# Planning constants moved into the integer metadata load, one remaining constants load, a new moving operand for the TensorE warm-up, and a reordered VectorE hand-over between the layers

A Trainium2 kernel in raw Bass, reviewed for correctness before it was run.

## The reference

~~~python
import numpy as np
import jax
import jax.numpy as jnp
def _softmax(x, axis=-1):
    return jax.nn.softmax(x, axis=axis)
def _gelu(x):
    return jax.nn.gelu(x, approximate=True)
def _silu(x):
    return jax.nn.silu(x)
def _sigmoid(x):
    return jax.nn.sigmoid(x)
def _layernorm(x, axis=-1, eps=1e-05):
    m = jnp.mean(x, axis=axis, keepdims=True)
    v = jnp.var(x, axis=axis, keepdims=True)
    return (x - m) / jnp.sqrt(v + eps)
def _scatter_add(tgt, idx, src, axis=0):
    return tgt.at[idx].add(src)
def _segment_sum(src, seg, n):
    return jax.ops.segment_sum(src, seg, n)
kernel_name = 'mk_cond_resid_d2_seqx_r8_b74d69'
def setup_inputs(seed: int=0):
    np.random.seed(seed)
    _w = jnp.asarray
    def _rec_inputs():
        import jax
        import jax.numpy as jnp
        _rk = jax.random.key(seed)
        x = -7.109e-05 + 0.9999 * jax.random.normal(jax.random.fold_in(_rk, 1), (64, 32, 512), jnp.float32)
        _lenS = 32 - jax.random.randint(jax.random.fold_in(_rk, 7), (64,), 0, max(1, 32 // 4) + 1, jnp.int32)
        _lenS2 = 32 - jax.random.randint(jax.random.fold_in(_rk, 8), (64,), 0, max(1, 32 // 4) + 1, jnp.int32)
        itok_B_0_15 = jax.random.randint(jax.random.fold_in(_rk, 11), (64,), 0, 16, jnp.int32)
        itok_B_0_23 = jax.random.randint(jax.random.fold_in(_rk, 12), (64,), 0, 24, jnp.int32)
        return (x, itok_B_0_15, itok_B_0_23)
    x, itok_B_0_15, itok_B_0_23 = _rec_inputs()
    def _L0_cond_setup():
        import jax, jax.numpy as jnp
        import numpy as np
        MAX_LORAS = 16
        IN, OUT = (512, 512)
        B, S = (8, 256)
        key = jax.random.key(seed)
        k1, k2, k3 = jax.random.split(key, 3)
        x = jax.random.normal(k1, (B, S, IN), dtype=jnp.float32)
        adapter_ids = jax.random.randint(k2, (B,), 0, MAX_LORAS)
        weight = jax.random.normal(k3, (MAX_LORAS, OUT, IN), dtype=jnp.float32) * 0.02
        return {'x': x, 'adapter_ids': adapter_ids, 'weight': weight}
    _L0_cond_all = _L0_cond_setup()
    _L0_cond_in = {k: v for k, v in _L0_cond_all.items() if k in ('weight',)}
    del _L0_cond_all
    def _L1_cond_setup():
        import jax, jax.numpy as jnp
        import numpy as np
        R = 16
        ALPHA = 32
        SCALING = ALPHA / R
        SLOTS = 32
        IN_F = 512
        OUT_F = 512
        B, T = (8, 128)
        key = jax.random.key(seed)
        k1, k2, k3, k4, k5, k6 = jax.random.split(key, 6)
        x = jax.random.normal(k1, (B, T, IN_F), dtype=jnp.float32)
        adapter_mapping = jax.random.randint(k2, (B,), 0, SLOTS, dtype=jnp.int32)
        W = jax.random.normal(k3, (OUT_F, IN_F), dtype=jnp.float32) * 0.02
        b = jax.random.normal(k4, (OUT_F,), dtype=jnp.float32) * 0.02
        lora_As = jax.random.normal(k5, (SLOTS, IN_F, R), dtype=jnp.float32) * 0.02
        lora_Bs = jax.random.normal(k6, (SLOTS, R, OUT_F), dtype=jnp.float32) * 0.02
        return {'x': x, 'adapter_mapping': adapter_mapping, 'W': W, 'b': b, 'lora_As': lora_As, 'lora_Bs': lora_Bs}
    _L1_cond_all = _L1_cond_setup()
    _L1_cond_in = {k: v for k, v in _L1_cond_all.items() if k in ('W', 'b', 'lora_As', 'lora_Bs')}
    del _L1_cond_all
    return {'x': x, 'itok_B_0_15': itok_B_0_15, 'itok_B_0_23': itok_B_0_23, 'L0_cond_weight': _L0_cond_in['weight'], 'L1_cond_W': _L1_cond_in['W'], 'L1_cond_b': _L1_cond_in['b'], 'L1_cond_lora_As': _L1_cond_in['lora_As'], 'L1_cond_lora_Bs': _L1_cond_in['lora_Bs']}
def reference(x, itok_B_0_15, itok_B_0_23, L0_cond_weight, L1_cond_W, L1_cond_b, L1_cond_lora_As, L1_cond_lora_Bs):
    import jax
    import jax.numpy as jnp
    def _L0_cond_ref(x, adapter_ids, weight):
        import jax, jax.numpy as jnp
        import numpy as np
        MAX_LORAS = 16
        IN, OUT = (512, 512)
        B, S = (8, 256)
        w = weight[adapter_ids]
        return jnp.einsum('bsi,boi->bso', x, w)
    def _L1_cond_ref(x, adapter_mapping, W, b, lora_As, lora_Bs):
        import jax, jax.numpy as jnp
        import numpy as np
        R = 16
        ALPHA = 32
        SCALING = ALPHA / R
        SLOTS = 32
        IN_F = 512
        OUT_F = 512
        B, T = (8, 128)
        base_out = jnp.einsum('bti,oi->bto', x, W) + b
        A = lora_As[adapter_mapping]
        Bm = lora_Bs[adapter_mapping]
        lora_h = jnp.einsum('bti,bir->btr', x, A)
        lora_out = jnp.einsum('btr,bro->bto', lora_h, Bm)
        return base_out + lora_out * SCALING
    x = x + _L0_cond_ref(x, itok_B_0_15, L0_cond_weight)
    x = x + _L1_cond_ref(x, itok_B_0_23, L1_cond_W, L1_cond_b, L1_cond_lora_As, L1_cond_lora_Bs)
    return x
_drawn_inputs = setup_inputs
def setup_inputs(seed=0):
    import zlib
    import numpy as np
    out = dict(_drawn_inputs(seed))
    spreads = {}
    factors = {'L1_cond_b': 3.658}
    for name, (base, spread) in spreads.items():
        noise = np.random.default_rng([zlib.crc32(name.encode()), seed]).standard_normal(out[name].shape)
        drawn = base * np.exp(spread * noise) if base else spread * noise
        out[name] = jnp.asarray(drawn.astype(out[name].dtype))
    for name, factor in factors.items():
        out[name] = (out[name] * factor).astype(out[name].dtype)
    return out
~~~

## The kernel before

This version passed the check below.

~~~python
import concourse.bass as bass
from concourse import mybir
from contextlib import ExitStack
B, T, D = 64, 32, 512
NA, SLOTS, R = 16, 32, 16
SCALING = 2.0
P = 128
C = D // P
G = P // T
MAXU = NA + (B - NA) // G
TABU = MAXU + 3
NSLOT = G * TABU
TILES = B // G
PAIRS = TILES // 2
NW = 4
RANKS = B + G
LT, IOTA, K4, B32, P32, P16, ODD, EVEN, ONE, MASK, IDENT = 0, 64, 192, 208, 240, 241, 242, 243, 244, 308, 564
NCONST = IDENT + P
PLAN_ONEHOT, PLAN_ALL = 2, 24
T_VISIT, T_RANK, T_ADAPTER, T_UNITS, T_VISITS, T_FIRST = 0, 32, 64, 88, 89, 90
NV = 20
def two_adapter_layers(nc, x, meta, weights, w1, bias, lora_a, lora_b, consts, out):
    f32, f32r, i32 = mybir.dt.float32, mybir.dt.float32r, mybir.dt.int32
    ALU, ACT, AX = mybir.AluOpType, mybir.ActivationFunctionType, mybir.AxisListType
    ctx = ExitStack()
    with ctx:
        def sb(name, shape, dt=f32):
            return ctx.enter_context(nc.sbuf_tensor(name, shape, dt))
        def bank(name):
            return ctx.enter_context(nc.psum_tensor(name, [P, 512], f32))
        def sem(name):
            return ctx.enter_context(nc.semaphore(name))
        cst = sb("cst", [P, NCONST])
        ident = cst[:, IDENT:IDENT + P]
        mt = sb("mt", [B, 66], i32)
        mf = sb("mf", [B, 66])
        same = sb("same", [B, B])
        within = sb("within", [B, 1])
        onehot = sb("onehot", [B, NA])
        below = sb("below", [B, NA])
        count = sb("count", [B, NA])
        fours = sb("fours", [B, NA, NA])
        units_of = sb("units_of", [B, NA])
        used = sb("used", [B, NA])
        prod = sb("prod", [B, 3, NA])
        before = sb("before", [B, 3])
        of_visit = sb("of_visit", [B, NV])
        leads = sb("leads", [B, 1])
        n_visits = sb("n_visits", [B, 1])
        n_units = sb("n_units", [B, 1])
        first = sb("first", [1, 1])
        slot_rank = sb("slot_rank", [B, 2])
        rank_m = sb("rank_m", [B, 1])
        place = sb("place", [B, NSLOT + B])
        m16 = sb("m16", [B, 32])
        table = sb("table", [1, 96], i32)
        rows = sb("rows", [P, TABU + TILES], i32)
        odd_part = sb("odd_part", [P, PAIRS])
        even_part = sb("even_part", [P, PAIRS])
        lora_rows = sb("lora_rows", [P, PAIRS], i32)
        w_raw = sb("w_raw", [P, NW, C, D])
        w_hi = sb("w_hi", [P, 2, C, D], f32r)
        w_lo = sb("w_lo", [P, 2, C, D], f32r)
        w1_raw = sb("w1_raw", [P, C, D])
        w1_hi = sb("w1_hi", [P, C, D], f32r)
        w1_lo = sb("w1_lo", [P, C, D], f32r)
        x_tok = sb("x_tok", [P, 4, D])
        xT_hi = sb("xT_hi", [P, 2, D], f32r)
        xT_lo = sb("xT_lo", [P, 2, D], f32r)
        y_tok = sb("y_tok", [P, 2, D])
        x1T = sb("x1T", [P, C, RANKS * T])
        x1_hi = sb("x1_hi", [P, 2, C, 2 * P], f32r)
        x1_lo = sb("x1_lo", [P, 2, C, 2 * P], f32r)
        a_raw = sb("a_raw", [P, 2, D])
        b_raw = sb("b_raw", [P, 2, D])
        a_hi = sb("a_hi", [P, D], f32r)
        a_lo = sb("a_lo", [P, D], f32r)
        b_hi = sb("b_hi", [P, D], f32r)
        b_lo = sb("b_lo", [P, D], f32r)
        h_own = sb("h_own", [P, 2 * P])
        h_hi = sb("h_hi", [P, 2 * P], f32r)
        h_lo = sb("h_lo", [P, 2 * P], f32r)
        bias_sb = sb("bias_sb", [P, D])
        o_tok = sb("o_tok", [P, 4, D])
        Y = [bank("Y0"), bank("Y1")]
        YT = [bank("YT0"), bank("YT1")]
        XT = [bank("XT0"), bank("XT1")]
        Hb = bank("Hb")
        S = bank("S")
        counts_ps = S[0:B, 0:NA]
        table_ps = S[0:1, 32:32 + 96]
        rows_ps = S[:, 128:128 + TABU + TILES]
        lora_ps = Hb[:, 0:2 * PAIRS]
        s_cst, s_ident, s_meta = sem("s_cst"), sem("s_ident"), sem("s_meta")
        s_w1, s_bias = sem("s_w1"), sem("s_bias")
        w_in = [sem(f"w_in{k}") for k in range(NW)]
        x_in = [sem(f"x_in{k}") for k in range(4)]
        a_in = [sem(f"a_in{k}") for k in range(2)]
        b_in = [sem(f"b_in{k}") for k in range(2)]
        o_out = [sem(f"o_out{k}") for k in range(4)]
        s_plan = sem("s_plan")
        first_ready = sem("first_ready")
        counts_ready = sem("counts_ready")
        tables_ps_ready = sem("tables_ps_ready")
        table_ready = sem("table_ready")
        lora_rows_ready = sem("lora_rows_ready")
        x_turned, x_hi_ready, x_lo_ready = sem("x_turned"), sem("x_hi_ready"), sem("x_lo_ready")
        w_here = sem("w_here")
        w_hi01_ready, w_hi23_ready = sem("w_hi01_ready"), sem("w_hi23_ready")
        w_lo01_ready, w_lo23_ready = sem("w_lo01_ready"), sem("w_lo23_ready")
        mm_half, mm_done, y_ready, y_turned, x1_ready = sem("mm_half"), sem("mm_done"), sem("y_ready"), sem("y_turned"), sem("x1_ready")
        w1_diag, w1_hi_ready, w1_lo_ready = sem("w1_diag"), sem("w1_hi_ready"), sem("w1_lo_ready")
        x1_hi_ready, x1_lo_ready = sem("x1_hi_ready"), sem("x1_lo_ready")
        a_turned, a_hi_ready, a_lo_ready = sem("a_turned"), sem("a_hi_ready"), sem("a_lo_ready")
        b_hi_ready, b_lo_ready = sem("b_hi_ready"), sem("b_lo_ready")
        h_done, h_own_ready, h_hi_ready, h_lo_ready = sem("h_done"), sem("h_own_ready"), sem("h_hi_ready"), sem("h_lo_ready")
        tile_done, o_free = sem("tile_done"), sem("o_free")
        o_ready = [sem("o_ready0"), sem("o_ready1")]
        row_at = sb("row_at", [P, 4], i32)
        row_copied, row_seen = sem("row_copied"), sem("row_seen")
        block = ctx.enter_context(nc.Block())
        def all_units(eng, unit, after_first=None):
            n = eng.value_load(table[0:1, T_UNITS:T_UNITS + 1], min_val=NA, max_val=MAXU)
            ran = eng.alloc_register(f"ran_{eng.engine.name}")
            last_k = eng.alloc_register(f"last_k_{eng.engine.name}")
            unit(0, 0)
            if after_first:
                after_first()
            unit(1, 1)
            with eng.Fori(2, n, 4) as v:
                unit(v, 2)
                unit(v + 1, 3)
                eng.reg_mov(ran, v + 2)
                eng.reg_mov(last_k, 2)
                with eng.If(v + 2 < n):
                    unit(v + 2, 0)
                    unit(v + 3, 1)
                    eng.reg_mov(ran, v + 4)
                    eng.reg_mov(last_k, 0)
            return eng.snap(ran, min_val=NA, max_val=MAXU), eng.snap(last_k, min_val=0, max_val=2)
        raw_flat = w_raw[:, :, :, :].rearrange("p n c d -> p (n c d)")
        hi_flat = w_hi[:, :, :, :].rearrange("p n c d -> p (n c d)")
        lo_flat = w_lo[:, :, :, :].rearrange("p n c d -> p (n c d)")
        class Visit:
            def __init__(self, eng):
                self.eng = eng
                self.seen, self.step, self.raw, self.half = [
                    eng.alloc_register(f"{what}_{eng.engine.name}") for what in ("seen", "step", "raw", "half")]
            def first(self):
                self.eng.reg_mov(self.seen, 1)
            def look_at(self, u):
                eng = self.eng
                before_u = eng.snap(self.seen, min_val=1, max_val=NA)
                seen = eng.value_load(table[0:1, bass.ds(T_VISIT + u, 1)], min_val=1, max_val=NA)
                eng.reg_mov(self.step, seen - before_u)
                eng.reg_mov(self.raw, C * D * ((seen + (NW - 1)) & (NW - 1)))
                eng.reg_mov(self.half, C * D * ((seen + 1) & 1))
                eng.reg_mov(self.seen, seen)
            def if_new(self, split):
                eng = self.eng
                with eng.If(eng.snap(self.step, min_val=-NA, max_val=NA) > 0):
                    split(eng.snap(self.seen, min_val=1, max_val=NA),
                          eng.snap(self.raw, min_val=0, max_val=C * D * (NW - 1)),
                          eng.snap(self.half, min_val=0, max_val=C * D))
        def all_pairs(eng, pair):
            with eng.Fori(0, PAIRS // 2 - 1) as half:
                g = 2 * half
                pair(g, 0, False)
                pair(g + 1, 1, False)
            pair(PAIRS - 2, 0, False)
            pair(PAIRS - 1, 1, True)
        @block.sync
        def _(sp):
            sp.dma_start(mt[:, :], meta).then_inc(s_meta, 16)
            sp.dma_start(cst[:, MASK:NCONST], consts[:, MASK:NCONST]).then_inc(s_ident, 16)
            sp.dma_start(w1_raw[:, :, :], w1).then_inc(s_w1, 16)
            def adapter_in(j, k, column):
                a = sp.value_load(table[0:1, bass.ds(column, 1)], min_val=0, max_val=NA - 1)
                if not isinstance(j, int):
                    sp.wait_ge(w_lo01_ready, j - 2)
                    sp.wait_ge(w_lo23_ready, j - 2)
                sp.dma_start(w_raw[:, k, :, :], weights[bass.ds(a, 1), :, :, :]).then_inc(w_in[k], 16)
            def report(j, k):
                sp.wait_ge(w_in[k], 4 * (j - k) + 16)
                sp.sem_inc(w_here, 1)
            sp.wait_ge(first_ready, 1)
            adapter_in(0, 0, T_FIRST)
            sp.wait_ge(table_ready, 6)
            n = sp.value_load(table[0:1, T_VISITS:T_VISITS + 1], min_val=1, max_val=NA)
            for j in range(1, NW):
                adapter_in(j, j, T_ADAPTER + j)
                report(j - 1, j - 1)
            issued1, issued3 = sp.alloc_register("issued1"), sp.alloc_register("issued3")
            sp.reg_mov(issued1, 16)
            sp.reg_mov(issued3, 16)
            with sp.If(n > NW):
                with sp.Fori(4, n, 4) as v:
                    adapter_in(v, 0, T_ADAPTER + v)
                    report(v - 1, 3)
                    adapter_in(v + 1, 1, T_ADAPTER + v + 1)
                    report(v, 0)
                    sp.reg_mov(issued1, 4 * v + 16)
                    with sp.If(v + 2 < n):
                        adapter_in(v + 2, 2, T_ADAPTER + v + 2)
                        report(v + 1, 1)
                        adapter_in(v + 3, 3, T_ADAPTER + v + 3)
                        report(v + 2, 2)
                        sp.reg_mov(issued3, 4 * v + 16)
            all1, all3 = sp.snap(issued1), sp.snap(issued3)
            sp.wait_ge(w_in[1], all1)
            sp.wait_ge(w_in[3], all3)
            sp.sem_inc(w_here, 1)
            sp.dma_start(bias_sb[:, :], bias).then_inc(s_bias, 16)
        @block.gpsimd
        def _(pool):
            def gather_x(u, k):
                if not isinstance(u, int) or u >= 4:
                    pool.wait_ge(y_ready, u - 3)
                if isinstance(u, int):
                    at = rows[:, u:u + 1]
                else:
                    pool.tensor_copy(row_at[:, k:k + 1], rows[:, bass.ds(u, 1)]).then_inc(row_copied, 1)
                    pool.wait_ge(row_copied, u - 3)
                    pool.sem_inc(row_seen, 1)
                    at = row_at[:, k:k + 1]
                pool.indirect_dma_start(x_tok[:, k, :], None, x, bass.IndirectOffsetOnAxis(ap=at, axis=0))\
                    .then_inc(x_in[k], 16)
            def gather_lora(g):
                for raw, rows_of, landed in ((a_raw, lora_a, a_in), (b_raw, lora_b, b_in)):
                    pool.indirect_dma_start(raw[:, g % 2, :], None, rows_of,
                                            bass.IndirectOffsetOnAxis(ap=lora_rows[:, g:g + 1], axis=0))\
                        .then_inc(landed[g % 2], 16)
            pool.sem_inc(o_free, 4)
            pool.sem_inc(row_copied, 1)
            pool.wait_ge(s_w1, 16)
            pool.wait_ge(s_ident, 16)
            for c in range(C):
                block_c = w1_raw[:, c, P * c:P * c + P]
                pool.tensor_tensor(block_c, block_c, ident, ALU.add).then_inc(w1_diag, 1)
            pool.wait_ge(table_ready, 1)
            for u in range(3):
                gather_x(u, u)
            pool.wait_ge(table_ready, 6)
            visit = Visit(pool)
            visit.first()
            def split(seen, raw, half):
                pool.wait_ge(w_hi23_ready, seen)
                pool.tensor_tensor(lo_flat[:, bass.ds(half + 2 * D, 2 * D)], raw_flat[:, bass.ds(raw + 2 * D, 2 * D)],
                                   hi_flat[:, bass.ds(half + 2 * D, 2 * D)], ALU.subtract).then_inc(w_lo23_ready, 1)
            def unit(u, k):
                if isinstance(u, int) and u == 0:
                    split(1, 0, 0)
                else:
                    visit.if_new(split)
                visit.look_at(u + 1)
                gather_x(u + 3, (k + 3) % 4)
            n = pool.value_load(table[0:1, T_UNITS:T_UNITS + 1], min_val=NA, max_val=MAXU)
            unit(0, 0)
            unit(1, 1)
            pool.wait_ge(lora_rows_ready, 1)
            gather_lora(0)
            with pool.Fori(2, n, 4) as v:
                unit(v, 2)
                unit(v + 1, 3)
                with pool.If(v + 2 < n):
                    unit(v + 2, 0)
                    unit(v + 3, 1)
            gather_lora(1)
            for g in range(PAIRS):
                if g + 2 < PAIRS:
                    pool.wait_ge(a_turned, g + 1)
                    pool.wait_ge(b_hi_ready, g + 1)
                    pool.wait_ge(b_lo_ready, g + 1)
                    gather_lora(g + 2)
                for s in range(2):
                    t = 2 * g + s
                    pool.wait_ge(o_ready[s], g + 2)
                    pool.indirect_dma_start(out, bass.IndirectOffsetOnAxis(ap=rows[:, TABU + t:TABU + t + 1], axis=0),
                                            o_tok[:, t % 4, :], None).then_inc(o_out[t % 4], 16)
                    if t >= 2:
                        pool.wait_ge(o_out[(t - 2) % 4], 16 * ((t - 2) // 4 + 1))
                        pool.sem_inc(o_free, 1)
            for k in range(4):
                pool.wait_ge(o_out[k], 16 * TILES // 4)
        @block.scalar
        def _(act):
            act.dma_start(cst[:, 0:MASK], consts[:, 0:MASK]).then_inc(s_cst, 16)
            act.sem_inc(x1_ready, 1)
            act.wait_ge(w1_diag, C)
            act.activation(w1_hi[:, :, :], w1_raw[:, :, :], ACT.Copy).then_inc(w1_hi_ready, 1)
            def rank_of(u):
                return act.value_load(table[0:1, bass.ds(T_RANK + u, 1)], min_val=0, max_val=B)
            def take_x1(u, k, r):
                act.wait_ge(y_turned, u + 1)
                act.wait_ge(x1_ready, u + 1)
                act.activation(x1T[:, :, bass.ds(T * r, P)], YT[k % 2][:, :].rearrange("p (c t) -> p c t", c=C),
                               ACT.Copy).then_inc(x1_ready, 1)
            visit = Visit(act)
            visit.first()
            def unit(u, k):
                q = k % 2
                late = k >= 2 or not isinstance(u, int)
                def split(seen, raw, half):
                    act.wait_ge(w_here, seen)
                    if late:
                        act.wait_ge(mm_half, u - 1)
                    act.activation(hi_flat[:, bass.ds(half, 2 * D)], raw_flat[:, bass.ds(raw, 2 * D)], ACT.Copy)\
                        .then_inc(w_hi01_ready, 1)
                    if late:
                        act.wait_ge(mm_done, u - 1)
                    act.activation(hi_flat[:, bass.ds(half + 2 * D, 2 * D)], raw_flat[:, bass.ds(raw + 2 * D, 2 * D)],
                                   ACT.Copy).then_inc(w_hi23_ready, 1)
                if isinstance(u, int) and u == 0:
                    split(1, 0, 0)
                else:
                    visit.if_new(split)
                if not isinstance(u, int):
                    r = rank_of(u - 2)
                if late:
                    act.wait_ge(mm_done, u - 1)
                act.wait_ge(x_turned, u + 1)
                act.activation(xT_hi[:, q, :], XT[q][:, :], ACT.Copy).then_inc(x_hi_ready, 1)
                visit.look_at(u + 1)
                if not isinstance(u, int):
                    take_x1(u - 2, k, r)
            act.wait_ge(table_ready, 6)
            n, _ = all_units(act, unit)
            def round_a(g):
                act.wait_ge(a_turned, g + 1)
                act.wait_ge(h_done, g + 1)
                act.activation(a_hi[:, :], S[:, :], ACT.Copy).then_inc(a_hi_ready, 1)
            def round_b(g, k):
                act.wait_ge(b_in[k], 8 * (g - k) + 16)
                act.wait_ge(tile_done, 2 * g + 1)
                act.activation(b_hi[:, :], b_raw[:, k, :], ACT.Copy).then_inc(b_hi_ready, 1)
            act.wait_ge(x1_ready, n - 1)
            act.activation(x1_hi[:, 0, :, :], x1T[:, :, 0:2 * P], ACT.Copy).then_inc(x1_hi_ready, 1)
            take_x1(n - 2, 0, rank_of(n - 2))
            round_b(0, 0)
            round_a(0)
            take_x1(n - 1, 1, rank_of(n - 1))
            act.wait_ge(x1_ready, n + 1)
            def pair(g, k, last):
                act.wait_ge(tile_done, 2 * g + 1)
                if not last:
                    act.activation(x1_hi[:, 1 - k, :, :], x1T[:, :, bass.ds(2 * P * (g + 1), 2 * P)], ACT.Copy)\
                        .then_inc(x1_hi_ready, 1)
                act.wait_ge(h_own_ready, g + 1)
                act.activation(h_hi[:, :], h_own[:, :], ACT.Copy).then_inc(h_hi_ready, 1)
                if not last:
                    round_a(g + 1)
                    round_b(g + 1, 1 - k)
            all_pairs(act, pair)
        @block.tensor
        def _(pe):
            pe.sem_inc(tile_done, 1)
            pe.sem_inc(h_done, 1)
            pe.wait_ge(s_cst, 16)
            pe.wait_ge(s_ident, 16)
            pe.wait_ge(s_plan, PLAN_ONEHOT)
            pe.matmul(counts_ps, cst[0:B, ONE:ONE + B], onehot[:, :], start=True, stop=True).then_inc(counts_ready, 1)
            pe.wait_ge(s_plan, PLAN_ALL)
            pe.matmul(table_ps[:, T_VISIT:T_VISIT + TABU], before[:, 2:3], place[:, 0:NSLOT:G], start=True, stop=True)
            pe.matmul(table_ps[:, T_ADAPTER:T_ADAPTER + NV], mf[:, 64:65], of_visit[:, :], start=True, stop=True)
            pe.matmul(table_ps[:, T_RANK:T_RANK + TABU], rank_m[:, :], place[:, 0:NSLOT:G], start=True, stop=True)
            for j in range(G):
                mm = pe.matmul(rows_ps[T * j:T * j + T, :], cst[0:B, B32:B32 + T], place[:, j:NSLOT + B:G],
                               start=True, stop=True)
            mm.then_inc(tables_ps_ready, 1)
            for j in range(G):
                for e in range(2):
                    mm = pe.matmul(lora_ps[T * j:T * j + T, PAIRS * e:PAIRS * (e + 1)], m16[:, :],
                                   place[:, NSLOT + 2 * j + e:NSLOT + B:8], start=True, stop=True)
            mm.then_inc(tables_ps_ready, 1)
            def turn_x(u, k):
                pe.wait_ge(x_in[k], 4 * (u - k) + 16)
                if k >= 2 or not isinstance(u, int):
                    pe.wait_ge(x_lo_ready, u - 1)
                for c in range(C):
                    mm = pe.transpose(XT[k % 2][:, P * c:P * c + P], x_tok[:, k, P * c:P * c + P], ident)
                mm.then_inc(x_turned, 1)
            def turn_y(u, k):
                q = k % 2
                pe.wait_ge(y_ready, u + 1)
                if k >= 2 or not isinstance(u, int):
                    pe.wait_ge(x1_ready, u)
                for c in range(C):
                    mm = pe.transpose(YT[q][:, P * c:P * c + P], y_tok[:, q, P * c:P * c + P], ident)
                mm.then_inc(y_turned, 1)
            seen_pe = pe.alloc_register("seen_pe")
            def products(u, k, seen, half):
                q = k % 2
                for c in range(C):
                    if c == 0:
                        pe.wait_ge(w_lo01_ready, seen)
                        pe.wait_ge(x_lo_ready, u + 1)
                    if c == 1:
                        turn_x(u + 1, (k + 1) % 4)
                    if c == 2:
                        if not (isinstance(u, int) and u == 0):
                            turn_y(u - 1, (k - 1) % 4)
                        pe.wait_ge(w_lo23_ready, seen)
                    if c == 3:
                        next_seen = pe.value_load(table[0:1, bass.ds(T_VISIT + u + 1, 1)], min_val=1, max_val=NA)
                        pe.reg_mov(seen_pe, next_seen)
                    xc = slice(P * c, P * c + P)
                    pe.matmul(Y[q][:, :], xT_hi[:, q, xc], w_hi[:, half, c, :], start=(c == 0), stop=False)
                    pe.matmul(Y[q][:, :], xT_hi[:, q, xc], w_lo[:, half, c, :], start=False, stop=False)
                    mm = pe.matmul(Y[q][:, :], xT_lo[:, q, xc], w_hi[:, half, c, :], start=False, stop=(c == C - 1))
                    if c == 1:
                        mm.then_inc(mm_half, 1)
                mm.then_inc(mm_done, 1)
            def unit(u, k):
                if isinstance(u, int) and u == 0:
                    products(u, k, 1, 0)
                    return
                seen = pe.snap(seen_pe, min_val=1, max_val=NA)
                with pe.If((seen & 1) > 0):
                    products(u, k, seen, 0)
                with pe.Else():
                    products(u, k, seen, 1)
            def turn_a(g, k):
                pe.wait_ge(a_in[k], 8 * (g - k) + 16)
                for c in range(C):
                    mm = pe.transpose(S[:, P * c:P * c + P], a_raw[:, k, P * c:P * c + P], ident)
                mm.then_inc(a_turned, 1)
            def keep_warm(times):
                for _ in range(times):
                    pe.matmul(XT[1][:, :], ident, cst[:, 0:512], start=True, stop=True)
            keep_warm(2)
            turn_x(0, 0)
            keep_warm(1)
            pe.wait_ge(table_ready, 6)
            n, _ = all_units(pe, unit)
            pe.wait_ge(lora_rows_ready, 1)
            turn_a(0, 0)
            turn_y(n - 1, 1)
            pe.wait_ge(w1_lo_ready, 1)
            def base(s, k, chunks):
                ts = slice(P * s, P * s + P)
                for c in chunks:
                    pe.matmul(Y[s][:, :], x1_hi[:, k, c, ts], w1_hi[:, c, :], start=(c == 0), stop=False)
                    pe.matmul(Y[s][:, :], x1_hi[:, k, c, ts], w1_lo[:, c, :], start=False, stop=False)
                    pe.matmul(Y[s][:, :], x1_lo[:, k, c, ts], w1_hi[:, c, :], start=False, stop=False)
            def adapted(s):
                ts = slice(P * s, P * s + P)
                pe.matmul(Y[s][:, :], h_hi[:, ts], b_hi[:, :], start=False, stop=False)
                pe.matmul(Y[s][:, :], h_hi[:, ts], b_lo[:, :], start=False, stop=False)
                pe.matmul(Y[s][:, :], h_lo[:, ts], b_hi[:, :], start=False, stop=True).then_inc(tile_done, 1)
            def pair(g, k, last):
                pe.wait_ge(x1_lo_ready, g + 1)
                pe.wait_ge(o_ready[0], g + 1)
                base(0, k, range(C))
                pe.wait_ge(a_lo_ready, g + 2)
                for c in range(C):
                    ac = slice(P * c, P * c + P)
                    pe.matmul(Hb[:, 0:2 * P], a_hi[:, ac], x1_hi[:, k, c, :], start=(c == 0), stop=False)
                    pe.matmul(Hb[:, 0:2 * P], a_hi[:, ac], x1_lo[:, k, c, :], start=False, stop=False)
                    mm = pe.matmul(Hb[:, 0:2 * P], a_lo[:, ac], x1_hi[:, k, c, :], start=False, stop=(c == C - 1))
                mm.then_inc(h_done, 1)
                if not last:
                    turn_a(g + 1, 1 - k)
                pe.wait_ge(o_ready[1], g + 1)
                base(1, k, range(C - 1))
                pe.wait_ge(h_lo_ready, g + 2)
                pe.wait_ge(b_lo_ready, g + 1)
                adapted(0)
                base(1, k, range(C - 1, C))
                adapted(1)
            all_pairs(pe, pair)
        @block.vector
        def _(dve):
            steps = [0]
            def step(ins):
                steps[0] += 1
                ins.then_inc(s_plan, 1)
            def settle():
                dve.wait_ge(s_plan, steps[0])
            for credited in (a_lo_ready, h_lo_ready, o_ready[0], o_ready[1]):
                dve.sem_inc(credited, 1)
            iota = cst[0:B, IOTA:IOTA + P]
            dve.wait_ge(s_meta, 16)
            step(dve.tensor_copy(mf[:, :], mt[:, :]))
            settle()
            dve.wait_ge(s_cst, 16)
            step(dve.tensor_scalar(onehot[:, :], iota[:, 0:NA], mf[:, 64:65], None, ALU.is_equal))
            assert steps[0] == PLAN_ONEHOT
            step(dve.tensor_reduce(first[:, :], mf[0:1, 0:B], AX.X, ALU.min))
            step(dve.scalar_tensor_tensor(same[:, :], mf[:, 0:B], mf[:, 64:65], cst[0:B, LT:LT + B],
                                          ALU.is_equal, ALU.mult))
            step(dve.tensor_scalar(below[:, :], iota[:, 0:NA], mf[:, 64:65], None, ALU.is_lt))
            settle()
            dve.tensor_copy(table[:, T_FIRST:T_FIRST + 1], first[:, :]).then_inc(first_ready, 1)
            dve.wait_ge(counts_ready, 1)
            step(dve.tensor_copy(count[:, :], counts_ps))
            settle()
            step(dve.tensor_tensor(fours[:, :, :], count[:, :].unsqueeze(2).to_broadcast([B, NA, NA]),
                                   cst[0:B, K4:K4 + NA].unsqueeze(1).to_broadcast([B, NA, NA]), ALU.is_gt))
            step(dve.tensor_reduce(within[:, :], same[:, :], AX.X, ALU.add))
            step(dve.tensor_tensor(prod[:, 1, :], count[:, :], below[:, :], ALU.mult))
            step(dve.tensor_scalar(used[:, :], count[:, :], 0.0, None, ALU.is_gt))
            settle()
            step(dve.tensor_reduce(units_of[:, :], fours[:, :, :], AX.X, ALU.add))
            settle()
            step(dve.tensor_tensor(prod[:, 0, :], units_of[:, :], below[:, :], ALU.mult))
            step(dve.tensor_tensor(prod[:, 2, :], used[:, :], below[:, :], ALU.mult))
            step(dve.tensor_reduce(n_visits[:, :], used[:, :], AX.X, ALU.add))
            step(dve.tensor_reduce(n_units[:, :], units_of[:, :], AX.X, ALU.add))
            settle()
            step(dve.tensor_reduce(before[:, :], prod[:, :, :], AX.X, ALU.add))
            step(dve.tensor_scalar(leads[:, :], within[:, :], 0.0, None, ALU.is_equal))
            settle()
            step(dve.scalar_tensor_tensor(slot_rank[:, 0:1], before[:, 0:1], float(G), within[:, :], ALU.mult, ALU.add))
            step(dve.tensor_tensor(slot_rank[:, 1:2], before[:, 1:2], within[:, :], ALU.add))
            settle()
            step(dve.tensor_scalar(place[:, 0:NSLOT], iota[:, 0:NSLOT], slot_rank[:, 0:1], None, ALU.is_equal))
            step(dve.tensor_scalar(place[:, NSLOT:NSLOT + B], iota[:, 0:B], slot_rank[:, 1:2], None, ALU.is_equal))
            step(dve.tensor_scalar(rank_m[:, :], slot_rank[:, 1:2], float(-B), None, ALU.add))
            step(dve.tensor_scalar(of_visit[:, :], iota[:, 0:NV], before[:, 2:3], leads[:, :], ALU.is_equal, ALU.mult))
            step(dve.tensor_scalar(m16[:, :], cst[0:B, ONE:ONE + 32], mf[:, 65:66], float(R), ALU.mult, ALU.mult))
            assert steps[0] == PLAN_ALL
            dve.wait_ge(tables_ps_ready, 1)
            dve.tensor_scalar(rows[:, :], rows_ps, cst[:, P32:P32 + 1], None, ALU.add).then_inc(table_ready, 1)
            dve.tensor_copy(table[:, T_ADAPTER:T_ADAPTER + NV], table_ps[:, T_ADAPTER:T_ADAPTER + NV]).then_inc(table_ready, 1)
            dve.tensor_scalar(table[:, T_VISIT:T_VISIT + TABU], table_ps[:, T_VISIT:T_VISIT + TABU], 1.0, None,
                              ALU.add).then_inc(table_ready, 1)
            dve.tensor_copy(table[:, T_UNITS:T_UNITS + 1], n_units[0:1, :]).then_inc(table_ready, 1)
            dve.tensor_copy(table[:, T_VISITS:T_VISITS + 1], n_visits[0:1, :]).then_inc(table_ready, 1)
            dve.tensor_scalar(table[:, T_RANK:T_RANK + TABU], table_ps[:, T_RANK:T_RANK + TABU], float(B), None,
                              ALU.add).then_inc(table_ready, 1)
            dve.wait_ge(tables_ps_ready, 2)
            dve.tensor_scalar(odd_part[:, :], lora_ps[:, PAIRS:2 * PAIRS], cst[:, ODD:ODD + 1], cst[:, P16:P16 + 1],
                              ALU.mult, ALU.add).then_inc(s_plan, 1)
            dve.tensor_scalar(even_part[:, :], lora_ps[:, 0:PAIRS], cst[:, EVEN:EVEN + 1], None, ALU.mult)\
                .then_inc(s_plan, 1)
            dve.wait_ge(s_plan, PLAN_ALL + 2)
            dve.tensor_tensor(lora_rows[:, :], even_part[:, :], odd_part[:, :], ALU.add).then_inc(lora_rows_ready, 1)
            def add_x(u, q, x_of_u):
                dve.wait_ge(mm_done, u + 1)
                dve.tensor_tensor(y_tok[:, q, :], Y[q][:, :], x_of_u, ALU.add).then_inc(y_ready, 1)
            visit = Visit(dve)
            visit.first()
            def split(seen, raw, half):
                dve.wait_ge(w_hi01_ready, seen)
                dve.tensor_tensor(lo_flat[:, bass.ds(half, 2 * D)], raw_flat[:, bass.ds(raw, 2 * D)],
                                  hi_flat[:, bass.ds(half, 2 * D)], ALU.subtract).then_inc(w_lo01_ready, 1)
            def unit(u, k):
                q = k % 2
                if not isinstance(u, int):
                    add_x(u - 2, q, x_tok[:, (k - 2) % 4, :])
                if isinstance(u, int) and u == 0:
                    split(1, 0, 0)
                else:
                    visit.if_new(split)
                visit.look_at(u + 1)
                dve.wait_ge(x_hi_ready, u + 1)
                dve.tensor_tensor(xT_lo[:, q, :], XT[q][:, :], xT_hi[:, q, :], ALU.subtract).then_inc(x_lo_ready, 1)
            def split_w1():
                dve.wait_ge(w1_hi_ready, 1)
                dve.tensor_tensor(w1_lo[:, :, :], w1_raw[:, :, :], w1_hi[:, :, :], ALU.subtract).then_inc(w1_lo_ready, 1)
            n, k = all_units(dve, unit, after_first=split_w1)
            x_flat = x_tok[:, :, :].rearrange("p k d -> p (k d)")
            add_x(n - 2, 0, x_flat[:, bass.ds(D * k, D)])
            dve.wait_ge(x1_hi_ready, 1)
            dve.tensor_tensor(x1_lo[:, 0, :, :], x1T[:, :, 0:2 * P], x1_hi[:, 0, :, :], ALU.subtract).then_inc(x1_lo_ready, 1)
            dve.wait_ge(b_hi_ready, 1)
            dve.tensor_tensor(b_lo[:, :], b_raw[:, 0, :], b_hi[:, :], ALU.subtract).then_inc(b_lo_ready, 1)
            add_x(n - 1, 1, x_flat[:, bass.ds(D * (k + 1), D)])
            dve.wait_ge(a_hi_ready, 1)
            dve.tensor_tensor(a_lo[:, :], S[:, :], a_hi[:, :], ALU.subtract).then_inc(a_lo_ready, 1)
            dve.wait_ge(s_bias, 16)
            def pair(g, k, last):
                if not last:
                    dve.wait_ge(x1_hi_ready, g + 2)
                    dve.tensor_tensor(x1_lo[:, 1 - k, :, :], x1T[:, :, bass.ds(2 * P * (g + 1), 2 * P)],
                                      x1_hi[:, 1 - k, :, :], ALU.subtract).then_inc(x1_lo_ready, 1)
                dve.wait_ge(h_done, g + 2)
                dve.wait_ge(h_lo_ready, g + 1)
                dve.tensor_tensor(h_own[:, :], Hb[:, 0:2 * P], cst[:, MASK:MASK + 2 * P], ALU.mult).then_inc(h_own_ready, 1)
                dve.wait_ge(h_hi_ready, g + 1)
                dve.tensor_tensor(h_lo[:, :], h_own[:, :], h_hi[:, :], ALU.subtract).then_inc(h_lo_ready, 1)
                if not last:
                    dve.wait_ge(a_hi_ready, g + 2)
                    dve.tensor_tensor(a_lo[:, :], S[:, :], a_hi[:, :], ALU.subtract).then_inc(a_lo_ready, 1)
                for s in range(2):
                    slot = 2 * k + s
                    dve.wait_ge(tile_done, 2 * g + s + 2)
                    dve.wait_ge(o_free, 2 * g + s + 1)
                    dve.tensor_tensor(o_tok[:, slot, :], Y[s][:, :], bias_sb[:, :], ALU.add).then_inc(o_ready[s], 1)
                if not last:
                    dve.wait_ge(b_hi_ready, g + 2)
                    dve.tensor_tensor(b_lo[:, :], b_raw[:, 1 - k, :], b_hi[:, :], ALU.subtract).then_inc(b_lo_ready, 1)
            all_pairs(dve, pair)
def constants():
    import numpy as np
    p = np.arange(P)
    c = np.zeros((P, NCONST), np.float32)
    b = np.arange(B)
    c[:B, LT:LT + B] = b[None, :] < b[:, None]
    c[:, IOTA:IOTA + P] = p[None, :]
    c[:, K4:K4 + NA] = G * np.arange(NA)
    c[:, B32:B32 + T] = T * p[:, None]
    c[:, P32], c[:, P16] = p % T, p % R
    c[:, ODD], c[:, EVEN] = p // R % 2, 1 - p // R % 2
    c[:, ONE:ONE + B] = 1
    c[:, MASK:MASK + 2 * P] = SCALING * (p[:, None] // R == np.arange(2 * P)[None, :] // T)
    c[:, IDENT:IDENT + P] = np.eye(P)
    return c
def kernel(x, itok_B_0_15, itok_B_0_23, L0_cond_weight, L1_cond_W, L1_cond_b, L1_cond_lora_As, L1_cond_lora_Bs):
    import numpy as np
    import concourse.bacc as bacc
    from concourse.bass_utils import run_bass_kernel_spmd
    ids, ms = np.asarray(itok_B_0_15), np.asarray(itok_B_0_23)
    turned = np.asarray(L0_cond_weight).transpose(0, 2, 1).reshape(NA, C, P, D).transpose(0, 2, 1, 3)
    arrays = {
        "x": np.ascontiguousarray(x).reshape(B * T, D),
        "meta": np.concatenate([np.broadcast_to(ids[None, :], (B, B)), ids[:, None], ms[:, None]], axis=1),
        "weights": turned,
        "w1": np.asarray(L1_cond_W).T.reshape(C, P, D).transpose(1, 0, 2),
        "bias": np.broadcast_to(np.asarray(L1_cond_b)[None, :], (P, D)),
        "lora_a": np.asarray(L1_cond_lora_As).transpose(0, 2, 1).reshape(SLOTS * R, D),
        "lora_b": np.asarray(L1_cond_lora_Bs).reshape(SLOTS * R, D),
        "consts": constants(),
    }
    arrays = {k: np.ascontiguousarray(v) for k, v in arrays.items()}
    nc = bacc.Bacc("TRN2", target_bir_lowering=False, num_devices=1)
    args = [nc.dram_tensor(k, v.shape, mybir.dt.from_np(v.dtype), kind="ExternalInput").ap() for k, v in arrays.items()]
    out = nc.dram_tensor("out", (B * T, D), mybir.dt.float32, kind="ExternalOutput").ap()
    two_adapter_layers(nc, *args, out)
    r = run_bass_kernel_spmd(nc, [arrays], core_ids=[0])
    return r.results[0]["out"].reshape(B, T, D)
~~~

## The change

The routing plan should start as soon as one small load lands, so the iota, ordering, unit and ones tables travel as integers with the adapter ids, and one VectorE copy turns them all to float. The remaining constants (mask, identity, per-partition offsets) come in one SP load that is only waited for where they are used. The TensorE warm-up then streams a chunk of the first adapter's weights, since the constants tile is now too narrow. At the layer boundary VectorE does the last residual add and the LoRA A split before the LoRA B split, because TensorE needs those first.

~~~diff
--- before.py
+++ after.py
@@ -13,9 +13,11 @@
 TILES = B // G
 PAIRS = TILES // 2
 NW = 4
 RANKS = B + G
-LT, IOTA, K4, B32, P32, P16, ODD, EVEN, ONE, MASK, IDENT = 0, 64, 192, 208, 240, 241, 242, 243, 244, 308, 564
+IDS, ID, SLOT, LT, IOTA, K4, B32, ONE = 0, 64, 65, 66, 130, 258, 274, 306
+NPLAN = ONE + B
+P32, P16, ODD, EVEN, MASK, IDENT = 0, 1, 2, 3, 4, 260
 NCONST = IDENT + P
 PLAN_ONEHOT, PLAN_ALL = 2, 24
 T_VISIT, T_RANK, T_ADAPTER, T_UNITS, T_VISITS, T_FIRST = 0, 32, 64, 88, 89, 90
 NV = 20
@@ -31,10 +33,10 @@
         def sem(name):
             return ctx.enter_context(nc.semaphore(name))
         cst = sb("cst", [P, NCONST])
         ident = cst[:, IDENT:IDENT + P]
-        mt = sb("mt", [B, 66], i32)
-        mf = sb("mf", [B, 66])
+        mt = sb("mt", [B, NPLAN], i32)
+        mf = sb("mf", [B, NPLAN])
         same = sb("same", [B, B])
         within = sb("within", [B, 1])
         onehot = sb("onehot", [B, NA])
         below = sb("below", [B, NA])
@@ -90,9 +92,9 @@
         counts_ps = S[0:B, 0:NA]
         table_ps = S[0:1, 32:32 + 96]
         rows_ps = S[:, 128:128 + TABU + TILES]
         lora_ps = Hb[:, 0:2 * PAIRS]
-        s_cst, s_ident, s_meta = sem("s_cst"), sem("s_ident"), sem("s_meta")
+        s_cst, s_meta = sem("s_cst"), sem("s_meta")
         s_w1, s_bias = sem("s_w1"), sem("s_bias")
         w_in = [sem(f"w_in{k}") for k in range(NW)]
         x_in = [sem(f"x_in{k}") for k in range(4)]
         a_in = [sem(f"a_in{k}") for k in range(2)]
@@ -171,9 +173,9 @@
             pair(PAIRS - 1, 1, True)
         @block.sync
         def _(sp):
             sp.dma_start(mt[:, :], meta).then_inc(s_meta, 16)
-            sp.dma_start(cst[:, MASK:NCONST], consts[:, MASK:NCONST]).then_inc(s_ident, 16)
+            sp.dma_start(cst[:, :], consts).then_inc(s_cst, 16)
             sp.dma_start(w1_raw[:, :, :], w1).then_inc(s_w1, 16)
             def adapter_in(j, k, column):
                 a = sp.value_load(table[0:1, bass.ds(column, 1)], min_val=0, max_val=NA - 1)
                 if not isinstance(j, int):
@@ -232,9 +234,9 @@
                         .then_inc(landed[g % 2], 16)
             pool.sem_inc(o_free, 4)
             pool.sem_inc(row_copied, 1)
             pool.wait_ge(s_w1, 16)
-            pool.wait_ge(s_ident, 16)
+            pool.wait_ge(s_cst, 16)
             for c in range(C):
                 block_c = w1_raw[:, c, P * c:P * c + P]
                 pool.tensor_tensor(block_c, block_c, ident, ALU.add).then_inc(w1_diag, 1)
             pool.wait_ge(table_ready, 1)
@@ -283,9 +285,8 @@
             for k in range(4):
                 pool.wait_ge(o_out[k], 16 * TILES // 4)
         @block.scalar
         def _(act):
-            act.dma_start(cst[:, 0:MASK], consts[:, 0:MASK]).then_inc(s_cst, 16)
             act.sem_inc(x1_ready, 1)
             act.wait_ge(w1_diag, C)
             act.activation(w1_hi[:, :, :], w1_raw[:, :, :], ACT.Copy).then_inc(w1_hi_ready, 1)
             def rank_of(u):
@@ -354,18 +355,16 @@
         @block.tensor
         def _(pe):
             pe.sem_inc(tile_done, 1)
             pe.sem_inc(h_done, 1)
-            pe.wait_ge(s_cst, 16)
-            pe.wait_ge(s_ident, 16)
             pe.wait_ge(s_plan, PLAN_ONEHOT)
-            pe.matmul(counts_ps, cst[0:B, ONE:ONE + B], onehot[:, :], start=True, stop=True).then_inc(counts_ready, 1)
+            pe.matmul(counts_ps, mf[:, ONE:ONE + B], onehot[:, :], start=True, stop=True).then_inc(counts_ready, 1)
             pe.wait_ge(s_plan, PLAN_ALL)
             pe.matmul(table_ps[:, T_VISIT:T_VISIT + TABU], before[:, 2:3], place[:, 0:NSLOT:G], start=True, stop=True)
-            pe.matmul(table_ps[:, T_ADAPTER:T_ADAPTER + NV], mf[:, 64:65], of_visit[:, :], start=True, stop=True)
+            pe.matmul(table_ps[:, T_ADAPTER:T_ADAPTER + NV], mf[:, ID:ID + 1], of_visit[:, :], start=True, stop=True)
             pe.matmul(table_ps[:, T_RANK:T_RANK + TABU], rank_m[:, :], place[:, 0:NSLOT:G], start=True, stop=True)
             for j in range(G):
-                mm = pe.matmul(rows_ps[T * j:T * j + T, :], cst[0:B, B32:B32 + T], place[:, j:NSLOT + B:G],
+                mm = pe.matmul(rows_ps[T * j:T * j + T, :], mf[:, B32:B32 + T], place[:, j:NSLOT + B:G],
                                start=True, stop=True)
             mm.then_inc(tables_ps_ready, 1)
             for j in range(G):
                 for e in range(2):
@@ -425,9 +424,11 @@
                     mm = pe.transpose(S[:, P * c:P * c + P], a_raw[:, k, P * c:P * c + P], ident)
                 mm.then_inc(a_turned, 1)
             def keep_warm(times):
                 for _ in range(times):
-                    pe.matmul(XT[1][:, :], ident, cst[:, 0:512], start=True, stop=True)
+                    pe.matmul(XT[1][:, :], ident, w_raw[:, 0, 0, :], start=True, stop=True)
+            pe.wait_ge(s_cst, 16)
+            pe.wait_ge(w_in[0], 16)
             keep_warm(2)
             turn_x(0, 0)
             keep_warm(1)
             pe.wait_ge(table_ready, 6)
@@ -477,26 +478,25 @@
             def settle():
                 dve.wait_ge(s_plan, steps[0])
             for credited in (a_lo_ready, h_lo_ready, o_ready[0], o_ready[1]):
                 dve.sem_inc(credited, 1)
-            iota = cst[0:B, IOTA:IOTA + P]
+            iota = mf[:, IOTA:IOTA + P]
             dve.wait_ge(s_meta, 16)
             step(dve.tensor_copy(mf[:, :], mt[:, :]))
             settle()
-            dve.wait_ge(s_cst, 16)
-            step(dve.tensor_scalar(onehot[:, :], iota[:, 0:NA], mf[:, 64:65], None, ALU.is_equal))
+            step(dve.tensor_scalar(onehot[:, :], iota[:, 0:NA], mf[:, ID:ID + 1], None, ALU.is_equal))
             assert steps[0] == PLAN_ONEHOT
             step(dve.tensor_reduce(first[:, :], mf[0:1, 0:B], AX.X, ALU.min))
-            step(dve.scalar_tensor_tensor(same[:, :], mf[:, 0:B], mf[:, 64:65], cst[0:B, LT:LT + B],
+            step(dve.scalar_tensor_tensor(same[:, :], mf[:, 0:B], mf[:, ID:ID + 1], mf[:, LT:LT + B],
                                           ALU.is_equal, ALU.mult))
-            step(dve.tensor_scalar(below[:, :], iota[:, 0:NA], mf[:, 64:65], None, ALU.is_lt))
+            step(dve.tensor_scalar(below[:, :], iota[:, 0:NA], mf[:, ID:ID + 1], None, ALU.is_lt))
             settle()
             dve.tensor_copy(table[:, T_FIRST:T_FIRST + 1], first[:, :]).then_inc(first_ready, 1)
             dve.wait_ge(counts_ready, 1)
             step(dve.tensor_copy(count[:, :], counts_ps))
             settle()
             step(dve.tensor_tensor(fours[:, :, :], count[:, :].unsqueeze(2).to_broadcast([B, NA, NA]),
-                                   cst[0:B, K4:K4 + NA].unsqueeze(1).to_broadcast([B, NA, NA]), ALU.is_gt))
+                                   mf[:, K4:K4 + NA].unsqueeze(1).to_broadcast([B, NA, NA]), ALU.is_gt))
             step(dve.tensor_reduce(within[:, :], same[:, :], AX.X, ALU.add))
             step(dve.tensor_tensor(prod[:, 1, :], count[:, :], below[:, :], ALU.mult))
             step(dve.tensor_scalar(used[:, :], count[:, :], 0.0, None, ALU.is_gt))
             settle()
@@ -516,10 +516,11 @@
             step(dve.tensor_scalar(place[:, 0:NSLOT], iota[:, 0:NSLOT], slot_rank[:, 0:1], None, ALU.is_equal))
             step(dve.tensor_scalar(place[:, NSLOT:NSLOT + B], iota[:, 0:B], slot_rank[:, 1:2], None, ALU.is_equal))
             step(dve.tensor_scalar(rank_m[:, :], slot_rank[:, 1:2], float(-B), None, ALU.add))
             step(dve.tensor_scalar(of_visit[:, :], iota[:, 0:NV], before[:, 2:3], leads[:, :], ALU.is_equal, ALU.mult))
-            step(dve.tensor_scalar(m16[:, :], cst[0:B, ONE:ONE + 32], mf[:, 65:66], float(R), ALU.mult, ALU.mult))
+            step(dve.tensor_scalar(m16[:, :], mf[:, ONE:ONE + 32], mf[:, SLOT:SLOT + 1], float(R), ALU.mult, ALU.mult))
             assert steps[0] == PLAN_ALL
+            dve.wait_ge(s_cst, 16)
             dve.wait_ge(tables_ps_ready, 1)
             dve.tensor_scalar(rows[:, :], rows_ps, cst[:, P32:P32 + 1], None, ALU.add).then_inc(table_ready, 1)
             dve.tensor_copy(table[:, T_ADAPTER:T_ADAPTER + NV], table_ps[:, T_ADAPTER:T_ADAPTER + NV]).then_inc(table_ready, 1)
             dve.tensor_scalar(table[:, T_VISIT:T_VISIT + TABU], table_ps[:, T_VISIT:T_VISIT + TABU], 1.0, None,
@@ -562,13 +563,13 @@
             x_flat = x_tok[:, :, :].rearrange("p k d -> p (k d)")
             add_x(n - 2, 0, x_flat[:, bass.ds(D * k, D)])
             dve.wait_ge(x1_hi_ready, 1)
             dve.tensor_tensor(x1_lo[:, 0, :, :], x1T[:, :, 0:2 * P], x1_hi[:, 0, :, :], ALU.subtract).then_inc(x1_lo_ready, 1)
-            dve.wait_ge(b_hi_ready, 1)
-            dve.tensor_tensor(b_lo[:, :], b_raw[:, 0, :], b_hi[:, :], ALU.subtract).then_inc(b_lo_ready, 1)
             add_x(n - 1, 1, x_flat[:, bass.ds(D * (k + 1), D)])
             dve.wait_ge(a_hi_ready, 1)
             dve.tensor_tensor(a_lo[:, :], S[:, :], a_hi[:, :], ALU.subtract).then_inc(a_lo_ready, 1)
+            dve.wait_ge(b_hi_ready, 1)
+            dve.tensor_tensor(b_lo[:, :], b_raw[:, 0, :], b_hi[:, :], ALU.subtract).then_inc(b_lo_ready, 1)
             dve.wait_ge(s_bias, 16)
             def pair(g, k, last):
                 if not last:
                     dve.wait_ge(x1_hi_ready, g + 2)
@@ -590,20 +591,25 @@
                 if not last:
                     dve.wait_ge(b_hi_ready, g + 2)
                     dve.tensor_tensor(b_lo[:, :], b_raw[:, 1 - k, :], b_hi[:, :], ALU.subtract).then_inc(b_lo_ready, 1)
             all_pairs(dve, pair)
+def integers(ids, slots):
+    import numpy as np
+    b = np.arange(B)
+    c = np.zeros((B, NPLAN), ids.dtype)
+    c[:, IDS:IDS + B], c[:, ID], c[:, SLOT] = ids[None, :], ids, slots
+    c[:, LT:LT + B] = b[None, :] < b[:, None]
+    c[:, IOTA:IOTA + P] = np.arange(P)[None, :]
+    c[:, K4:K4 + NA] = G * np.arange(NA)
+    c[:, B32:B32 + T] = T * b[:, None]
+    c[:, ONE:ONE + B] = 1
+    return c
 def constants():
     import numpy as np
     p = np.arange(P)
     c = np.zeros((P, NCONST), np.float32)
-    b = np.arange(B)
-    c[:B, LT:LT + B] = b[None, :] < b[:, None]
-    c[:, IOTA:IOTA + P] = p[None, :]
-    c[:, K4:K4 + NA] = G * np.arange(NA)
-    c[:, B32:B32 + T] = T * p[:, None]
     c[:, P32], c[:, P16] = p % T, p % R
     c[:, ODD], c[:, EVEN] = p // R % 2, 1 - p // R % 2
-    c[:, ONE:ONE + B] = 1
     c[:, MASK:MASK + 2 * P] = SCALING * (p[:, None] // R == np.arange(2 * P)[None, :] // T)
     c[:, IDENT:IDENT + P] = np.eye(P)
     return c
 def kernel(x, itok_B_0_15, itok_B_0_23, L0_cond_weight, L1_cond_W, L1_cond_b, L1_cond_lora_As, L1_cond_lora_Bs):
@@ -613,9 +619,9 @@
     ids, ms = np.asarray(itok_B_0_15), np.asarray(itok_B_0_23)
     turned = np.asarray(L0_cond_weight).transpose(0, 2, 1).reshape(NA, C, P, D).transpose(0, 2, 1, 3)
     arrays = {
         "x": np.ascontiguousarray(x).reshape(B * T, D),
-        "meta": np.concatenate([np.broadcast_to(ids[None, :], (B, B)), ids[:, None], ms[:, None]], axis=1),
+        "meta": integers(ids, ms),
         "weights": turned,
         "w1": np.asarray(L1_cond_W).T.reshape(C, P, D).transpose(1, 0, 2),
         "bias": np.broadcast_to(np.asarray(L1_cond_b)[None, :], (P, D)),
         "lora_a": np.asarray(L1_cond_lora_As).transpose(0, 2, 1).reshape(SLOTS * R, D),
~~~

## The check

The check is the build for the chip, then a run in the instruction-level simulator with its race detector on. The run must end, and the outputs must be finite and agree with the reference within bounds. The ways it can end:

A. it passes
B. a data race: two accesses to the same memory (SBUF, PSUM or DRAM) that nothing orders, a PSUM bank conflict among them
C. a semaphore race: a wait that different increments can meet, or an increment or clear that is not ordered with a wait and can change what the wait sees
D. deadlock or hang: instructions wait on each other for ever, whether the build finds the cycle, the simulator stops, or the run times out
E. NaN or inf turns up in an output or on the way
F. wrong values: finite, but they differ from the reference by more than the check allows
G. a read of memory that was never written or still holds another tile's data, or an access out of bounds
H. the build refuses the kernel: no space, an operand or instruction that the hardware rules do not allow, or a check of the builder such as low-precision accumulation
I. the chip stops the program with an error

## The review, before the run

**Layout of the moved constants.** The columns are IDS 0..63, ID 64, SLOT 65, LT 66..129, IOTA 130..257, K4 258..273, B32 274..305 and ONE 306..369, so NPLAN = 370. `integers` fills the same ranges and keeps the int32 dtype. `iota[:, 0:NSLOT]` needs 124 of 128 columns. The new `cst` has 388 columns, with MASK at 4..259 and IDENT at 260..387. All values are small integers, exact in fp32. SBUF grows by about 1.2 KiB per partition to roughly 195 KiB, which fits.

**Plan ordering.** `mf` is written in step 1. VectorE calls `settle()` before reading it, and TensorE waits for `PLAN_ONEHOT` = 2, which comes after step 1. The steps still count to 24, so both asserts hold.

**`cst` readers.** Pool waits `s_cst` before using `ident`. VectorE waits before `cst[:, P32:P32 + 1]`, which also covers MASK, ODD and EVEN. TensorE waits before `keep_warm(2)`. ScalarE no longer touches `cst`. Safe.

**Deadlock.** `w_in[0]` depends on `first_ready`, which needs only VectorE steps 1 to 5. The new TensorE waits come after the table matmuls, so no cycle appears.

**VectorE reorder.** ScalarE gives `b_hi` then `a_hi` without needing `b_lo`. `a_hi` needs `turn_a(0, 0)`, which TensorE issues before `turn_y(n - 1, 1)`. TensorE asks for `b_lo_ready` only late in pair 0, and `round_b(1)` waits `tile_done` 3. `a_raw`, `b_raw`, S and `b_hi` reuse stay ordered.

**The warm-up operand deserves the least trust.** `keep_warm` used to read `cst`, which is never rewritten. It now reads `w_raw[:, 0, 0, :]`, slot 0 of a four-deep ring. The first write is covered by `pe.wait_ge(w_in[0], 16)`, so there is no unwritten read. The rewrite is `adapter_in(4, 0)`, gated only by `w_lo01_ready >= 2` and `w_lo23_ready >= 2`. Those count VectorE and Pool splits, not TensorE reads.

- `keep_warm(2)` precedes `turn_x(0, 0)`. Its `x_turned` = 1 is awaited by ScalarE in unit 0, before the split for visit 2. That read is ordered before the rewrite.
- `keep_warm(1)` comes after the transposes that raise `x_turned`. The next TensorE increments are `x_turned` = 2 and `mm_half` = 1, inside `products(0)`.

Suppose the first adapter has at most four rows. Visit 2 then starts at unit 1, where `late` is false. ScalarE waits only for `w_here` 2 and writes both hi halves. VectorE unit 1 has no `add_x`. Pool splits visit 2 before `gather_x(4, 0)` waits on `y_ready`. Both lo semaphores reach 2, and SP issues the load into slot 0 with no edge from the third warm-up matmul. That is an unordered read and DMA write, however far apart in time.

If the first adapter has five or more rows, visit 2 starts at unit 2 or later. `act.wait_ge(mm_half, u - 1)` then closes the gap. With 64 draws over 16 adapters, at most four rows for the lowest id has a chance of about 0.63. The loop over v = 4 runs whenever more than four adapters are used, which is almost certain. The data would normally still be right, since the load comes microseconds later and the warm-up result in `XT[1]` is overwritten by `turn_x(1)`. The race detector is therefore the likely reporter.

**Semaphore race on `w_in[0]`.** TensorE's wait for 16 precedes `x_turned` = 1 and so precedes load 4's increments. SP also waits for load 0 before issuing load 4. Safe.

**Operands and numerics.** The warm-up matmul is fp32 128x128 by 128x512, one bank, with finite data. `XT[1]` is read only after `x_turned` = 2. The split arithmetic is unchanged.

Chances: A 0.32, B 0.57, C 0.04, D 0.02, E 0.01, F 0.01, G 0.01, H 0.01, I 0.01.

Forecast: B

## The result

The version failed with a data race.

~~~text
RaceCondition: Single-core race (core 0)
WRITE(w_raw) without proper synchronization with prior op READ(w_raw) which is PE instruction #23, but this WRITE is only synchronized with PE instructions through #22. The current op is SDMA packets on HWDGE queue of SP (qSPDynamicHW) engines 0,1,2,3,4,5,6,7,8,9,10,11,12,13,14,15 (#7 on engine 0).
Prior Instruction I-1572 :  PE Matmult out=[dt.float32@XT1_set:[[512, 128], [1, 512]]] in=[dt.float32@w_raw_set:[[8192, 128], [1, 512]], dt.float32@cst_set+260:[[388, 128], [1, 128]]] start_tensor_calc=True stop_tensor_calc=True tile_size=(128, 128) tile_position=(0, 0) 
Current Instruction I-160 :  SP DMACopy out=[dt.float32@w_raw_set:[[8192, 128], [1, 2048]], R64[SP_bcreg0_lo:SP_bcreg0_hi]] in=[dt.float32@weights_set:R[SP_tmp_158][[2048, 128], [1, 2048]], R64[SP_bcreg0_lo:SP_bcreg0_hi]] queue=qSPDynamicHW mode=Copy oob_is_err=True cce_op=AluOpType.bypass single_packet=False ant_dge_precooked=True  update:S[w_in0]+=16
~~~

## The repair

A later version passed the same check. Against the failing version:

~~~diff
--- before.py
+++ after.py
@@ -425,12 +425,11 @@
                 mm.then_inc(a_turned, 1)
             def keep_warm(times):
                 for _ in range(times):
-                    pe.matmul(XT[1][:, :], ident, w_raw[:, 0, 0, :], start=True, stop=True)
+                    pe.matmul(XT[1][:, 0:2 * P], ident, cst[:, MASK:MASK + 2 * P], start=True, stop=True)
             pe.wait_ge(s_cst, 16)
-            pe.wait_ge(w_in[0], 16)
+            keep_warm(4)
+            turn_x(0, 0)
             keep_warm(2)
-            turn_x(0, 0)
-            keep_warm(1)
             pe.wait_ge(table_ready, 6)
             n, _ = all_units(pe, unit)
             pe.wait_ge(lora_rows_ready, 1)
~~~

## Why

**The fault.** The change points the TensorE warm-up at a buffer that is rewritten later:

`pe.matmul(XT[1][:, :], ident, w_raw[:, 0, 0, :], start=True, stop=True)`

Before the change its moving operand was `cst`, whose two parts are each loaded once and never written again. Slot 0 of `w_raw` belongs to a ring of `NW = 4` slots. The added `pe.wait_ge(w_in[0], 16)` orders the reads after the first write of the slot. Nothing added orders the next write after the reads.

**The read.** Counting TensorE's matmuls and transposes from 1: one for the counts, three for the tables, four for `rows_ps` and eight for `lora_ps` make 16. `keep_warm(2)` makes 18. The four transposes of `turn_x(0, 0)` make 22, and `keep_warm(1)` is 23. That agrees with READ #23 and "only synchronized with PE instructions through #22". The prior instruction's operands, `XT1_set`, `w_raw_set` at offset 0 and `cst_set+260` (IDENT = 260), are those of a warm-up matmul.

**The write.** The DMACopy goes to `w_raw` at offset 0 and ends with `update:S[w_in0]+=16`. Two places in the code do that. `adapter_in(0, 0, T_FIRST)` comes before the read, so this is `adapter_in(v, 0, T_ADAPTER + v)`, first run at v = 4.

**The missing edge.** At v = 4 SP waits for `w_lo01_ready` and `w_lo23_ready` to reach 2. They reach 2 with the VectorE and Pool splits of the second visit, which follow ScalarE's rounding of it.

- If that visit starts at unit 1, `late` is false there, and ScalarE's split waits only for `w_here`.
- ScalarE has already waited for `x_turned` = 1 in unit 0. The last transpose, #22, raises it.
- The wait for `x_turned` = 2 comes after the split in unit 1.
- VectorE's unit 1 has no `add_x`, and Pool splits before `gather_x(4, 0)` waits on `y_ready`.

The chain from TensorE to SP therefore ends at #22. The two warm-ups before `turn_x(0, 0)` lie inside it, and the third does not. Had the second visit begun at unit 2 or later, `act.wait_ge(mm_half, u - 1)` would have reached past #23. The message thus implies a second visit at unit 1, which means at most four rows for the first adapter.

**The repair.** The curing line is the new moving operand, `cst[:, MASK:MASK + 2 * P]`. `cst` has a single write, and the kept `pe.wait_ge(s_cst, 16)` comes before every warm-up. With no TensorE read of `w_raw` left, the rewrite of slot 0 has no TensorE reader to respect. The hazard is gone, not hidden.

Dropping `pe.wait_ge(w_in[0], 16)` follows from that. The wait protected only the warm-up's read, and it made `turn_x(0, 0)` wait for the first weight load.

The narrower output `XT[1][:, 0:2 * P]` matches the 256-column operand. The new counts, 4 and 2 in place of 2 and 1, keep 1536 streamed columns. Counts and width do not bear on the race. The integer metadata, the single `cst` load and the VectorE reorder are unchanged in the passing version, so they did not cause the failure.

A smaller repair would move the single warm-up in front of `turn_x(0, 0)`, so that `x_turned` = 1 covers all three reads. Not run.

**Not settled.** The adapter counts of the run are inferred, not printed. The base of the DMA's "#7" is not shown: only counting from 0 makes it the fifth adapter load. The write is identified by its slot and semaphore instead. How close in time the two accesses came is not shown either.

## On a chip

By the code, wrong output is not to be expected: the third warm-up writes only `XT[1]`, whose 512 columns the four transposes of `turn_x(1, 1)` overwrite before `x_turned` = 2 lets ScalarE or VectorE read them, and the DMA's own data is unaffected by a late read. The Trainium skill page on SBUF says engine and DMA ports are separate and cannot contend; that concerns the ports, not the order of accesses. Because the racing read's result is discarded, in all likelihood only the checker objects here; no chip run is shown.

## The review in hindsight

The review forecast B and named both accesses: the third warm-up matmul, and the load of slot 0 at v = 4. The deciding step was to look past the new `pe.wait_ge(w_in[0], 16)`, which covers only the first write, and ask what holds back the next one: "Those count VectorE and Pool splits, not TensorE reads."

It then separated the warm-ups by their place around `turn_x(0, 0)`. It found that `x_turned` = 1 covers the first two and that the third is left to `x_turned` = 2 or `mm_half` = 1. The tool's "through #22" is exactly that border.

It also found the condition on the data, a first adapter with at most four rows, from `late` and the units of four rows. It gave this a chance of about 0.63, which fits the 0.32 left on A. Reading alone could not settle the drawn ids. Its remarks on the plan, `cst` and the VectorE reorder are in line with the later version, which keeps those parts and passes.

## What to carry to other kernels

When a read is moved from a buffer written once to a slot of a ring, check two edges: the write before the read, and the read before the slot's next write. A wait on the load's semaphore gives only the first. For the second, find which engine's progress the refill waits on, and follow that chain back to the last instruction of the reader it covers. A reader whose result is thrown away, such as a warm-up matmul, still counts as a reader for the race detector.
